# A change to a kernel

A Trainium2 kernel in raw Bass. Each change is traced through the code before it is run; then its result is given, and at the end why.

## The inputs

From the reference program:

~~~python
kernel_name = 'mk_gnn_ffn_d1_gnn_r32_958f5f'
~~~

The reference program's inputs, by name, type and shape:

~~~text
x: float32 [3125, 256]
src: int32 [50000]
dst: int32 [50000]
edge_attr_5: float32 [50000, 5]
node_type_19: int32 [3125]
L0_gnn_Wk: float32 [19, 256, 192]
L0_gnn_bk: float32 [19, 192]
L0_gnn_Wq: float32 [19, 256, 192]
L0_gnn_bq: float32 [19, 192]
L0_gnn_Wv: float32 [19, 256, 192]
L0_gnn_bv: float32 [19, 192]
L0_gnn_Wa: float32 [19, 512, 256]
L0_gnn_ba: float32 [19, 256]
L0_gnn_gamma: float32 [19, 256]
L0_gnn_beta: float32 [19, 256]
L0_gnn_w_time: float32 [32]
L0_gnn_b_time: float32 [32]
L0_ffn_gate_w: float32 [256, 16]
L0_ffn_gate_b: float32 [16]
L0_ffn_w1: float32 [16, 256, 512]
L0_ffn_b1: float32 [16, 512]
L0_ffn_w2: float32 [16, 512, 256]
L0_ffn_b2: float32 [16, 256]
L0_ffn_gamma: float32 [256]
L0_ffn_beta: float32 [256]
~~~

## The kernel

This version passes the check below. Parts that the changes do not touch are left out, as marked.

~~~python
from contextlib import ExitStack
import concourse.bass as bass
from concourse import mybir
P = 128
F32 = mybir.dt.float32
BF16 = mybir.dt.bfloat16
I32 = mybir.dt.int32
ALU = mybir.AluOpType
ACT = mybir.ActivationFunctionType
AX_X = mybir.AxisListType.X
RMAX = bass.bass_isa.ReduceOp.max
NODES = 3125
EDGES = 50000
TILES = -(-NODES // P)
TYPES = 19
IN = 256
KC = IN // P
PROJ = 192
TD = 32
HEADS = 4
DK = 56
HD = HEADS * DK
HEAD_SCALE = 1.0 / 56.0 ** 0.5
EPS = 1e-5
WCOLS = 2 * PROJ + DK
ROW = 2 * HD
EXPERTS = 16
FF = 512
FC = FF // P
EC = 400
HG = 20
C = 4
BLOCKS = 2 * TILES
WIN = 8
WCOL = WIN * C
GMAX = -(-(2 * EDGES // C + BLOCKS + 4 * WIN) // 16) * 16
UNITS = EC // 4
# ... lines 38 to 43 stand in the diff
ROUND = 1.5 * 2.0 ** 23
TWO_PI = 6.283185307179586
PEN = -1e30
MINIT = -1e20
SUMW = HEADS * (DK + 1)
PVW = SUMW + TD
PAY = 5
PCOL = 2 * C
PW = 3 * TD
# ... lines 53 to 55 left out
class Chain:
    def __init__(self, eng, sem):
        self.eng, self.sem, self.base, self.n = eng, sem, 0, 0
    def mark(self, ins):
        ins.then_inc(self.sem, 1)
        self.n += 1
    def wait(self, n=None):
        self.eng.wait_ge(self.sem, self.base + (self.n if n is None else n))
    def link(self, ins):
        self.mark(ins)
        self.wait()
    def at(self, base):
        self.base, self.n = base, 0
def build(nc, cst, ids, attr, x, types, types_col, Wk, Wv, Wq, bk, bv, bq, Wa, ba, gb, wt, bt,
          gate_w, gate_b, ew, b2, fgb, out):
    with ExitStack() as ctx:
        def sb(name, shape, dt=F32):
            return ctx.enter_context(nc.sbuf_tensor(name, shape, dt))
        def sem(name):
            return ctx.enter_context(nc.semaphore(name))
        ell = nc.dram_tensor("ell", [GMAX * C * P, PAY], F32, kind="Internal").ap()
        kv = nc.dram_tensor("kv", [TILES * P + 1, ROW], F32, kind="Internal").ap()
        order = nc.dram_tensor("order", [TCOLS * P, 1], I32, kind="Internal").ap()
        rows_in, agg_rows, out_rows = (nc.dram_tensor(n, [TILES * P + 1, IN], F32, kind="Internal").ap()
# ... lines 80 to 92 stand in the diff
        lnv = sb("lnv", [P, 6, TILES])
        mean, rstd = lnv[:, 0, :], lnv[:, 5, :]
        acc_all = sb("acc", [P, BLOCKS, PVW])
        acc = acc_all[:, :, 0:SUMW].rearrange("p b (h d) -> p b h d", h=HEADS)
        esum = acc_all[:, :, SUMW:PVW]
        ones_sq = sb("ones_sq", [P, P])
        zero = sb("zero", [P, 16 * C * PAY])
        dummy = sb("hold_in", [P, 4])
        init_done = sb("init_done", [P, 1])
        ones = sb("ones", [P, TILES])
        ones_row = sb("ones_row", [1, P])
        node_of = sb("node_of", [P, TCOLS], I32)
        tile_type = sb("tile_type", [P, TT])
        tile_type_i = sb("tile_type_i", [P, TT], I32)
        pairs_i = sb("pairs_i", [P, 1], I32)
        place_i = sb("place_i", [P, TILES], I32)
        row_i = sb("row_i", [P, TILES], I32)
        type_i = sb("type_i", [P, TILES], I32)
        idx_in, idx_out = ([sb(f"{n}{b}", [P, 1], I32) for b in range(2)] for n in ("idx_in", "idx_out"))
        rows_g = [sb(f"rows_g{b}", [P, IN]) for b in range(2)]
        rows_t = [sb(f"rows_t{b}", [P, KC, P]) for b in range(2)]
        rows_o = [sb(f"rows_o{b}", [P, ROW]) for b in range(2)]
        oh_tile = [sb(f"oh_tile{b}", [P, P]) for b in range(2)]
        accflat = acc_all[:, :, :].rearrange("p a b -> p (a b)")
        ARENA = 26600
        arena = sb("arena", [P, ARENA])
# ... lines 119 to 121 left out
            def take(self, *shape, dt=F32):
                n = 1
                for s in shape:
                    n *= s
                words = n if dt != BF16 else (n + 1) // 2
                v = arena[:, self.at:self.at + words]
                self.at += words
                assert self.at <= ARENA, self.at
                if dt != F32:
                    v = v.bitcast(dt)
                if len(shape) == 2:
                    v = v.rearrange("p (a b) -> p a b", a=shape[0])
                elif len(shape) == 3:
                    v = v.rearrange("p (a b c) -> p a b c", a=shape[0], b=shape[1])
                elif len(shape) == 4:
                    v = v.rearrange("p (a b c d) -> p a b c d", a=shape[0], b=shape[1], c=shape[2])
                return v
        bank = [ctx.enter_context(nc.psum_tensor(f"bank{i}", [P, 512], F32)) for i in range(8)]
        s1 = Arena()
        ids_i = s1.take(2, EC, dt=I32)
        tmp_i = s1.take(2, EC, dt=I32)
        idf = s1.take(2, EC)
        hif = s1.take(2, EC)
        lohb = s1.take(2, EC, 2, dt=BF16)
        lof = s1.take(2, EC)
        pay = s1.take(2, EC, PAY)
        pay_i = pay.bitcast(I32)
        ohl = s1.take(2, HG, P, dt=BF16)
        ohh = s1.take(2, HG, TILES + 1, dt=BF16)
        identb = s1.take(P, dt=BF16)
        lohs = s1.take(2, 4, 2, dt=BF16)
        oht = s1.take(2, 4, P)
        junk = s1.take(4, P)
        ohhf = s1.take(4, TILES)
        selp = s1.take(4, 2, TILES)
        selv = s1.take(4, 2)
        rank = s1.take(4)
        rtot = s1.take(4)
        rank_i = s1.take(4, dt=I32)
        quad_i = s1.take(4, dt=I32)
        quad = s1.take(4)
        padp = s1.take(4)
        slotf = s1.take(4)
        slot = s1.take(2, 4, dt=I32)
        stage = s1.take(2, 4, PAY)
        stage_i = stage.bitcast(I32)
# ... lines 168 to 173 stand in the diff
        fillf = s1.take(4)
# ... lines 175 to 180 stand in the diff
        at_q = s2.at
        q_rest = s2.take(KC, TYPES, PROJ - DK)
        b_kvq = s2.take(WCOLS)
        bq_rest = s2.take(PROJ - DK)
        so_at = [EC * TILES]
        def so(*shape):
            n = shape[0] * (shape[1] if len(shape) > 1 else 1)
            v = accflat[:, so_at[0]:so_at[0] + n]
# ... lines 189 to 196 left out
        tnum_i = so(TYPES).bitcast(I32)
# ... lines 198 to 202 left out
        payw_i = payw.bitcast(I32)
# ... lines 204 to 211 left out
        idx = [s3.take(C, dt=I32) for _ in range(4)]
# ... lines 213 to 226 left out
        agg = s4.take(TILES, IN)
        inv = s4.take(BLOCKS, HEADS)
# ... lines 229 to 233 left out
        xn2 = accflat[:, 0:TILES * IN].rearrange("p (t n) -> p t n", t=TILES)
# ... lines 235 to 251 left out
        items_i = items.bitcast(I32)
        item_of = s5.take(MCOLS, 3)
        item_of_i = item_of.bitcast(I32)
        place5 = s5.take(PICKS)
        hi5 = s5.take(PICKS)
        place5_i = s5.take(PICKS, dt=I32)
        num5 = s5.take(4, EXPERTS)
        num5_i = s5.take(EXPERTS, dt=I32)
        first_i = s5.take(EXPERTS + 1, dt=I32)
        firstf = s5.take(EXPERTS + 1)
        pairs5_i = s5.take(1, dt=I32)
        so_at[0] = TILES * IN
        sel = so(PICKS, EXPERTS)
        sel1, sel2 = sel[:, 0:TILES, :], sel[:, TILES:PICKS, :]
# ... lines 266 to 272 stand in the diff
            s_g3 s_pvc s_ptp s_ptc s_pang s_rnd s_pen s_e0 s_pool3 s_sc0 s_sc1 s_agg s_init s_dvf s_dvs s_xn
            s_last s_w40 s_w41 s_w4m s_gb s_typ4 s_oht4 s_bn s_xraw s_gbp s_z4 s_x5 s_tp5 s_t5 s_w5 s_gps s_lg
            s_xn2 s_e5 s_e5d s_we0 s_we1 s_o5 s_dv4""".split()
        S = {n: sem(n) for n in names}
        passes = [{n: sem(f"s_{n}_{name}") for n in ("idx_in", "idx_out", "in0", "in1", "turned", "rows", "onehot",
# ... lines 278 to 282 left out
        GROUPS = EC // HG
# ... lines 284 to 287 left out
        def chunk_total(eng):
            return eng.value_load(start_i[0:1, BLOCKS:BLOCKS + 1], min_val=BLOCKS, max_val=GMAX - 48)
# ... lines 290 to 303 left out
        def flat(ap):
            return ap.rearrange("p o n -> p (o n)")
        @block.sync
        def _(sp):
# ... lines 308 to 311 left out
            sp.dma_start(type_i[:, :], types_col).then_inc(S["s_types"], 16)
# ... lines 313 to 315 left out
            for k in range(2):
                sp.dma_start(kv[0:1, HD * k:HD * k + HD], zero[0:1, 0:HD]).then_inc(S["s_kvz"], 16)
# ... lines 318 to 329 left out
            for k in range(KC):
                sp.dma_start(w_kvq[:, k, :, 0:PROJ], Wk[:, k, :, :]).then_inc(S["s_w"], 16)
                sp.dma_start(w_kvq[:, k, :, PROJ:2 * PROJ], Wv[:, k, :, :]).then_inc(S["s_w"], 16)
                sp.dma_start(w_kvq[:, k, :, 2 * PROJ:WCOLS], Wq[:, k, :, 0:DK]).then_inc(S["s_w"], 16)
                sp.dma_start(q_rest[:, k, :, :], Wq[:, k, :, DK:PROJ]).then_inc(S["s_w"], 16)
            sp.dma_start(b_kvq[0:TYPES, 0:PROJ], bk).then_inc(S["s_w"], 16)
            sp.dma_start(b_kvq[0:TYPES, PROJ:2 * PROJ], bv).then_inc(S["s_w"], 16)
            sp.dma_start(b_kvq[0:TYPES, 2 * PROJ:WCOLS], bq[:, 0:DK]).then_inc(S["s_w"], 16)
            sp.dma_start(bq_rest[0:TYPES, :], bq[:, DK:PROJ]).then_inc(S["s_w"], 16)
# ... lines 339 to 342 left out
            pairs = tile_pairs(sp)
            kvq, outp = passes[0:2]
            for b in range(2):
                sp.wait_ge(kvq[f"put{b}"], 16 * pairs)
# ... lines 347 to 352 stand in the diff
            sp.dma_start(wtb[:, 1, :], bt.to_broadcast([P, TD])).then_inc(S["s_wt"], 16)
            def window(w, at):
                sp.dma_start(payw[:, at, :].rearrange("p (i c) w -> p i (c w)", c=C),
                             ell_win[w, :, :, :].rearrange("o p i w -> (o p) i w")).then_inc(S["s_payw"], 16)
            for w in range(RING - 1):
                if w:
                    sp.wait_ge(S["s_payw"], 16 * w)
                window(slice(w, w + 1), slice(w * WCOL, (w + 1) * WCOL))
# ... lines 361 to 367 left out
                sp.wait_ge(S["s_pen"], pieces_done)
                sp.wait_ge(S["s_idx"], indices_done)
                sp.wait_ge(S["s_payw"], loaded)
                window(bass.ds(w_at, 1), bass.ds(at, WCOL))
            sp.wait_ge(S["s_last"], 1)
            sp.wait_ge(S["s_pool3"], 1)
            sp.wait_ge(S["s_payw"], 16 * ((total + WIN - 1) // WIN + 2))
            for k in range(KC):
                sp.dma_start(w_out[:, k, :, :], Wa[:, k, :, :]).then_inc(s_w4[k], 16)
                if k:
                    sp.wait_ge(S["s_w4m"], 1)
                sp.dma_start(w_low, Wa[:, KC + k, :, :]).then_inc(s_w4[k], 16)
            sp.dma_start(b_out[0:TYPES, :], ba).then_inc(S["s_gb"], 16)
# ... lines 381 to 386 stand in the diff
            sp.dma_start(agg, out_rows[1:, :].rearrange("(t p) n -> p t n", p=P)).then_inc(S["s_od"], 16)
            sp.wait_ge(outp["product"], 2 * pairs)
            sp.dma_start(xraw, x.rearrange("(t p) n -> p t n", p=P)).then_inc(S["s_xraw"], 16)
            sp.wait_ge(S["s_z4"], TILES)
# ... lines 391 to 393 left out
            sp.dma_start(fgb_sb, fgb.to_broadcast([P, 2 * IN])).then_inc(S["s_w5"], 16)
# ... lines 395 to 400 left out
            sp.dma_start(rows_in[1:, :].rearrange("(t p) n -> p t n", p=P), xn2).then_inc(S["s_xw"], 16)
            sp.wait_ge(S["s_scat5"], 16 * PICKS)
# ... lines 403 to 405 left out
            with sp.Fori(1, EXPERTS // 2, 1) as e:
                for b in range(2):
                    done = sp.value_load(first_i[0:1, bass.ds(2 * e + b - 1, 1)], min_val=1, max_val=MT)
                    sp.wait_ge(S["s_outs5"], done)
# ... lines 410 to 413 left out
            for k, half in enumerate((moe, moe2)):
                sp.dma_start(half, picked[1 + k * TILES * P:1 + (k + 1) * TILES * P, :]
                             .rearrange("(t p) n -> p t n", p=P)).then_inc(S["s_po"], 16)
            out_t = out.rearrange("(t p) n -> t p n", p=P)
            with sp.Fori(0, TILES, 1) as t:
                sp.wait_ge(S["s_o5"], t + 1)
                sp.dma_start(out_t[bass.ds(t, 1), :, :].rearrange("o p n -> (o p) n"), flat(xn[:, bass.ds(t, 1), :]))\
# ... lines 421 to 423 left out
        def _(pool):
            pool.memset(dummy[:, :], 0.0).then_inc(S["s_hold"], 1)
            def hold(n):
                pool.wait_ge(S["s_hold"], n)
                pool.tensor_tensor(dummy[:, 0:1], dummy[:, 1:2], dummy[:, 2:3], ALU.add).then_inc(S["s_hold"], 1)
            pool.wait_ge(S["s_order"], 1)
            pool.wait_ge(S["s_full"], 16)
            hold(1)
            for t in range(TILES):
                pool.indirect_dma_start(
                    out=order, out_offset=bass.IndirectOffsetOnAxis(ap=place_i[:, t:t + 1], axis=0),
                    in_=row_i[:, t:t + 1], in_offset=None, bounds_check=TCOLS * P - 1,
                    oob_is_err=False).then_inc(S["s_scat"], 16)
# ... lines 437 to 443 stand in the diff
                hold(2 + l * (UNITS + 1))
                with pool.Fori(0, UNITS // 2, 1) as i:
                    for b in range(2):
                        pool.wait_ge(S["s_slot"], 2 * i + b + 1 + l * UNITS)
                        hold(2 * i + b + 3 + l * (UNITS + 1))
                        for c in range(4):
                            pool.indirect_dma_start(
                                out=ell, out_offset=bass.IndirectOffsetOnAxis(ap=slot[:, b, c:c + 1], axis=0),
                                in_=stage[:, b, c, :], in_offset=None, bounds_check=GMAX * C * P - 1,
                                oob_is_err=False).then_inc(s_sc[b], 16)
            def by_type(sems, table_in, table_out, width, held, pairs, source_in, source_out, last_out, given=0):
                def fetch(j, b, first=False):
# ... lines 456 to 460 left out
                    hold(held(j))
                    pool.indirect_dma_start(
                        out=rows_g[b][:, :], out_offset=None, in_=table_in,
                        in_offset=bass.IndirectOffsetOnAxis(ap=idx_in[b][:, 0:1], axis=0),
                        bounds_check=TILES * P, oob_is_err=False).then_inc(sems[f"in{b}"], 16)
                def put(j, b, first=False):
# ... lines 467 to 471 left out
                    hold(held(j + 2) + 1)
                    pool.indirect_dma_start(
                        out=table_out, out_offset=bass.IndirectOffsetOnAxis(ap=idx_out[b][:, 0:1], axis=0),
                        in_=rows_o[b][:, 0:width], in_offset=None, bounds_check=last_out,
# ... lines 476 to 481 left out
                with pool.Fori(1, pairs, 1) as h:
# ... lines 483 to 485 left out
                for b in range(2):
                    pool.wait_ge(sems[f"in{b}"], 16 * (pairs + 1))
                    pool.wait_ge(sems[f"put{b}"], 16 * pairs)
                hold(held(2 * pairs + 2))
            def held_from(base):
                return lambda j: base + j if isinstance(j, int) and j < 2 else base + 2 * j - 2
            pool.wait_ge(S["s_full"], 32)
            pool.wait_ge(S["s_rin"], 16)
            pool.wait_ge(S["s_kvz"], 16 * 5)
            HELD2 = 2 + 2 * (UNITS + 1)
# ... lines 496 to 502 stand in the diff
                                 .rearrange("p c o -> p (c o)")).then_inc(S["s_idx"], 1)
                pool.wait_ge(S["s_idx"], g + 1)
                hold(g + HELD)
                for c in range(C):
                    pool.indirect_dma_start(
                        out=rows[:, j * C + c, :], out_offset=None, in_=kv,
                        in_offset=bass.IndirectOffsetOnAxis(ap=idx[j][:, c:c + 1], axis=0)).then_inc(s_g[j], 16)
# ... lines 510 to 513 left out
            rounds = (total + 5) // 4
            with pool.Fori(1, rounds, 1) as h:
                for j in range(4):
                    pool.wait_ge(S["s_pvd"], 4 * h + j - 2)
                    pool.wait_ge(s_g[j], 16 * C * h)
                    gather(4 * h + j, j)
            for j in range(4):
# ... lines 521 to 528 stand in the diff
            hold(HELD4 + 4 * pairs + 3)
            for t in range(PICKS):
                pool.indirect_dma_start(
                    out=dispatch, out_offset=bass.IndirectOffsetOnAxis(ap=place5_i[:, t:t + 1], axis=0),
                    in_=items_i[:, t, :], in_offset=None, bounds_check=MCOLS * P - 1,
                    oob_is_err=False).then_inc(S["s_scat5"], 16)
            pool.wait_ge(S["s_full"], 64)
            pool.wait_ge(S["s_xw"], 16)
            word = lambda k: lambda j: item_of_i[:, bass.ds(j, 1), k]
            by_type(passes[2], rows_in, picked, IN, held_from(HELD4 + 4 * pairs + 4), expert_pairs(pool),
                    word(0), word(1), PICKS * P, given=2)
        @block.scalar
        def _(act):
# ... lines 542 to 556 left out
            def by_type(sems, pieces):
# ... lines 558 to 563 left out
                def give(j, b, first=False):
# ... lines 565 to 567 left out
                    for to, at, n in pieces:
                        last = act.copy(rows_o[b][:, to:to + n], bank[3 + b][:, at:at + n])
                    last.then_inc(sems["out"], 1)
# ... lines 571 to 603 left out
            def embed_rows(g, j):
# ... lines 605 to 607 left out
                for k in range(2):
                    act.copy(rows[:, j * C:(j + 1) * C, HD * k + PROJ:HD * k + HD], src).then_inc(S["s_gap"], 1)
            def exponentials(g, b):
# ... lines 611 to 615 left out
                act.copy(pv[b][:, 0:C, SUMW:PVW], emb[:, bass.ds((g % (2 * WIN)) * C, C), 0, :]).then_inc(S["s_e0"], 1)
# ... lines 617 to 664 left out
            def hidden_out(j, b, e, eb):
                act.wait_ge(s_we[eb], 16 * (e + 1))
                act.wait_ge(passes[2]["product"], j + 1)
                for f in range(FC):
                    act.activation(ht[:, b, f, :], bank[3][:, f * P:(f + 1) * P], ACT.Relu,
                                   bias=wexp[:, eb, EW - FC + f:EW - FC + f + 1]).then_inc(S["s_relu5"], 1)
# ... lines 671 to 676 left out
        def _(pe):
            pe.wait_ge(S["s_cnt"], 1)
            pe.matmul(bank[0][:, 0:TILES * TYPES], tri, oh_node.rearrange("p t y -> p (t y)"), start=True, stop=True)
            pe.matmul(bank[1][:, 0:TILES * TYPES], ones_sq[:, :], oh_node.rearrange("p t y -> p (t y)"),
                      start=True, stop=True).then_inc(S["s_cntp"], 1)
            pe.wait_ge(S["s_order"], 1)
            def counts(n, b, l, first=False):
# ... lines 684 to 686 left out
                for c in range(HG):
                    last = pe.matmul(bank[b][:, c * TILES:(c + 1) * TILES], ohl[:, b, c, :],
                                     ohh[:, b, c, 0:TILES], start=True, stop=True)
                last.then_inc(S["s_hps"], 1)
            def places(i, b, l):
                n = 2 * i + b + 1 + l * UNITS
                pe.wait_ge(S["s_rows"], n)
                for c in range(4):
                    pe.matmul(bank[2 + b][:, c * P:(c + 1) * P], lohs[:, b, c, 0:1].to_broadcast([P, P]),
                              identb, start=True, stop=True)
                for c in range(4):
                    pe.matmul(bank[4 + b][:, c * P:(c + 1) * P], lohs[:, b, c, 0:1].to_broadcast([P, P]),
                              identb, start=True, stop=False)
                    last = pe.matmul(bank[4 + b][:, c * P:(c + 1) * P], lohs[:, b, c, 1:2].to_broadcast([P, P]),
                                     identb, start=False, stop=True)
                last.then_inc(S["s_copy"], 1)
                pe.wait_ge(S["s_oht"], n)
                for c in range(4):
                    pe.matmul(bank[6 + b][:, (2 * c) * TILES:(2 * c + 1) * TILES], oht[:, b, c, :],
                              flat(excl[:, bass.ds((2 * i + b) * 4 + c, 1), :]), start=True, stop=True)
                    last = pe.matmul(bank[6 + b][:, (2 * c + 1) * TILES:(2 * c + 2) * TILES], oht[:, b, c, :],
                                     base, start=True, stop=True)
                last.then_inc(S["s_pg"], 1)
            for l in range(2):
                for b in range(2):
                    counts(b, b, l, l == 0)
# ... lines 713 to 718 stand in the diff
            def by_type(sems, weights, bias, width):
                def turn(j, b, first=False):
                    pe.wait_ge(sems[f"in{b}"], 16 * (j // 2 + 1))
                    if not first:
                        pe.wait_ge(sems["rows"], j)
                    for k in range(KC):
                        last = pe.transpose(bank[2][:, k * P:(k + 1) * P], rows_g[b][:, k * P:(k + 1) * P], ident)
                    last.then_inc(sems["turned"], 1)
                def product(j, b, first=False):
                    kind = pe.value_load(tile_type_i[0:1, bass.ds(j, 1)], min_val=0, max_val=TYPES - 1)
# ... lines 729 to 734 left out
                    for k in range(KC):
                        last = pe.matmul(to, rows_t[b][:, k, :], weights[:, k, bass.ds(kind, 1), :]
                                         .rearrange("p o n -> p (o n)"), start=False, stop=(k == KC - 1))
                    last.then_inc(sems["product"], 1)
# ... lines 739 to 743 left out
                pairs = tile_pairs(pe)
                with pe.Fori(1, pairs, 1) as h:
# ... lines 746 to 748 left out
            def pass_out(sems):
                pairs = tile_pairs(pe)
                return (sems["rows"], 2 * pairs + 1), (sems["out"], 2 * pairs)
# ... lines 752 to 759 left out
            def piece_angles(i):
# ... lines 761 to 763 left out
                for k in range(2):
                    last = pe.matmul(bank[3 + k][:, 0:C * PW], piecet[0:PCOL * PAY, :],
                                     embw[0:PCOL * PAY, k * C:(k + 1) * C, :, :].rearrange("p c k d -> p (c k d)"),
                                     start=True, stop=True)
                last.then_inc(S["s_pang"], 1)
            def chunk(g, b):
                pe.wait_ge(S["s_pvd"], g + 2)
                pe.wait_ge(S["s_e0"], g + 1)
                for c in range(C):
                    last = pe.matmul(bank[b][:, 0:PVW], ident, pv[b][:, c, :], start=(c == 0), stop=(c == C - 1))
                last.then_inc(s_pa[b], 1)
# ... lines 775 to 795 left out
            def turn5(t, b):
                pe.wait_ge(S["s_x5"], t + 1)
                for k in range(KC):
                    last = pe.transpose(bank[b][:, k * P:(k + 1) * P], xt5[:, b, k * P:(k + 1) * P], ident)
                last.then_inc(S["s_tp5"], 1)
# ... lines 801 to 813 left out
            pe.wait_ge(S["s_cnt5"], 1)
            for k in range(2):
                picks = sel[:, k * TILES:(k + 1) * TILES, :].rearrange("p t y -> p (t y)")
                pe.matmul(bank[k][:, 0:TILES * EXPERTS], tri, picks, start=True, stop=True)
                last = pe.matmul(bank[5 + k][:, 0:TILES * EXPERTS], ones_sq[:, :], picks, start=True, stop=True)
            last.then_inc(S["s_cntp5"], 1)
            moe_pass = passes[2]
            def turn(j, b, first=False):
# ... lines 822 to 824 left out
                for k in range(KC):
                    last = pe.transpose(bank[2][:, k * P:(k + 1) * P], rows_g[b][:, k * P:(k + 1) * P], ident)
                last.then_inc(moe_pass["turned"], 1)
            def expert_tile(j, b, e, eb):
                turn(j + 1, 1 - b)
                pe.wait_ge(s_we[eb], 16 * (e + 1))
                for f in range(FC):
                    for k in range(KC):
                        last = pe.matmul(bank[3][:, f * P:(f + 1) * P], wexp[:, eb, k * FF + f * P:k * FF + (f + 1) * P],
                                         rows_t[b][:, k, :], start=(k == 0), stop=(k == KC - 1))
                last.then_inc(moe_pass["product"], 1)
# ... lines 836 to 838 left out
                for f in range(FC):
                    pe.wait_ge(S["s_relu5"], FC * j + f + 1)
                    last = pe.matmul(to, ht[:, b, f, :], wexp[:, eb, KC * FF + f * IN:KC * FF + (f + 1) * IN],
                                     start=False, stop=(f == FC - 1))
                last.then_inc(S["s_outs5"], 1)
            pe.wait_ge(S["s_ready5"], 1)
# ... lines 845 to 847 left out
        def _(dve):
# ... lines 849 to 857 left out
            dve.wait_ge(S["s_types"], 16)
            dve.wait_ge(S["s_con"], 16)
            ch.link(dve.tensor_copy(type_f, type_i[:, :]))
            dve.tensor_tensor(oh_node, iota[:, 0:TYPES].unsqueeze(1).to_broadcast([P, TILES, TYPES]),
                              type_f.unsqueeze(2).to_broadcast([P, TILES, TYPES]), ALU.is_equal).then_inc(S["s_cnt"], 1)
            ch.mark(dve.tensor_scalar(tgrid, iota[:, 0:TT], float(P), None, ALU.mult))
            ch.mark(dve.tensor_scalar(place, iota[:, 0:TILES], float(P), 1.0, ALU.mult, ALU.add))
            ch.wait()
            ch.mark(dve.tensor_scalar(row_i[:, :], place, pidx, None, ALU.add))
            dve.wait_ge(S["s_cntp"], 1)
# ... lines 868 to 875 left out
            flat2 = lambda v: v.rearrange("p y t -> p (y t)")
# ... lines 877 to 895 left out
            dve.tensor_copy(place_i[:, :], place).then_inc(S["s_order"], 1)
# ... lines 897 to 908 left out
            ch.wait()
# ... lines 910 to 920 left out
            def slots(u, b, l, first=False):
# ... lines 922 to 924 left out
                dve.tensor_scalar(oht[:, b, :, :], bank[2 + b][:, :].rearrange("p (c n) -> p c n", c=4), pidx, None,
                                  ALU.is_equal).then_inc(S["s_oht"], 1)
# ... lines 927 to 934 left out
                ch.link(dve.tensor_tensor(selp, bank[6 + b][:, 0:8 * TILES].rearrange("p (c k b) -> p c k b", c=4, k=2),
                                          ohhf.unsqueeze(2).to_broadcast([P, 4, 2, TILES]), ALU.mult))
                ch.link(dve.tensor_reduce(selv, selp, AX_X, ALU.add))
                ch.mark(dve.tensor_tensor(rtot, rank, selv[:, :, 0], ALU.add))
                ch.link(dve.tensor_scalar(padp, hif[:, l, at], float(TILES), PAD_SLOT, ALU.is_ge, ALU.mult))
                ch.link(dve.tensor_copy(rank_i, rtot))
                dve.tensor_scalar(quad_i, rank_i, 2, None, ALU.logical_shift_right).then_inc(S["s_dvf"], 1)
# ... lines 942 to 944 left out
                dve.scalar_tensor_tensor(slotf, quad, float((P - 1) * C), rtot, ALU.mult, ALU.add)\
# ... lines 946 to 954 left out
            for l in range(2):
# ... lines 956 to 961 left out
                with dve.Fori(0, TILES, 1) as t:
                    dve.tensor_tensor_scan(excl[:, :, bass.ds(t, 1)].rearrange("p e o -> p (e o)"),
                                           ones[:, 0:1].to_broadcast([P, EC]),
# ... lines 965 to 973 stand in the diff
                ch.link(dve.tensor_scalar(chunks_i, maxdeg, float(C - 1), None, ALU.add))
                ch.link(dve.tensor_scalar(chunks_i, chunks_i, 2, None, ALU.logical_shift_right))
                ch.link(dve.tensor_copy(chunks, chunks_i))
                ch.link(dve.tensor_scalar(chunks, chunks, 1.0, None, ALU.max))
                o = l * TILES
                ch.link(dve.tensor_tensor_scan(startf[:, o + 1:o + TILES + 1], ones[:, :], chunks,
                                               startf[:, o:o + 1], ALU.mult, ALU.add))
# ... lines 981 to 990 stand in the diff
                    ch.mark(dve.tensor_copy(fills_i[:, 2:3], fills_i[:, 1:2]))
                    ch.link(dve.memset(fills_i[:, 0:1], 0))
                dve.tensor_copy(fillf[:, 2:3], fillf[:, 1:2]).then_inc(S["s_start"], 1)
                row_parts(0, 0, l)
                k0 = ch.base + ch.n
# ... lines 996 to 998 left out
                per = ch.base + ch.n - k0
# ... lines 1000 to 1008 left out
            def ln_rest(k):
                me, mo, ve, vo = (stats[:, :, j] for j in (1, 4, 2, 5))
                ch.mark(dve.tensor_tensor(lnv[:, 0, :], me, mo, ALU.add))
                ch.mark(dve.tensor_tensor(lnv[:, 1, :], me, mo, ALU.subtract))
# ... lines 1013 to 1021 left out
            with dve.Fori(0, TILES, 1) as t:
                dve.bn_stats(flat(stats[:, bass.ds(t, 1), :]), flat(xn[:, bass.ds(t, 1), :])).then_inc(S["s_dvs"], 1)
            dve.wait_ge(S["s_dvs"], TILES)
            ln_rest(1)
            with dve.Fori(0, TILES, 1) as t:
                tl, ti = flat(xn[:, bass.ds(t, 1), :]), bass.ds(t, 1)
                dve.tensor_scalar(tl, tl, mean[:, ti], rstd[:, ti], ALU.subtract, ALU.mult).then_inc(S["s_xn"], 1)
# ... lines 1029 to 1031 left out
            for j in range(3):
                n = min(DK, PROJ - DK - j * DK)
                ch.mark(dve.tensor_tensor(q[:, :, :, 0:n], q[:, :, :, 0:n], q_rest[:, :, :, j * DK:j * DK + n], ALU.add))
                ch.link(dve.tensor_tensor(qb[:, 0:n], qb[:, 0:n], bq_rest[0:TYPES, j * DK:j * DK + n], ALU.add))
            dve.memset(init_done[:, :], 0.0).then_inc(S["s_fold"], 1)
            def by_type(sems):
                def one_hot(j, b, first=False):
                    if not first:
                        dve.wait_ge(sems["product"], j - 1)
                    dve.tensor_scalar(oh_tile[b][0:TYPES, :], tile_type[0:TYPES, bass.ds(j, 1)]
                                      .to_broadcast([TYPES, P]), pidx[0:TYPES, :], None,
                                      ALU.is_equal).then_inc(sems["onehot"], 1)
                for b in range(2):
                    one_hot(b, b, True)
                pairs = tile_pairs(dve)
                with dve.Fori(1, pairs, 1) as h:
                    for b in range(2):
                        one_hot(2 * h + b, b)
                for b in range(2):
                    dve.wait_ge(sems[f"put{b}"], 16 * pairs)
                dve.wait_ge(sems["rows"], 2 * pairs + 1)
# ... lines 1053 to 1059 stand in the diff
            ch.mark(dve.memset(esum[:, :, :], 0.0))
            ch.mark(dve.memset(rows[:, 3 * C:4 * C, :], 0.0))
            ch.mark(dve.memset(roundc, ROUND))
            ch.mark(dve.memset(piece, 0.0))
# ... lines 1064 to 1066 left out
            ch.wait()
            ch.mark(dve.memset(rescale, 1.0))
            ch.link(dve.tensor_scalar(wtb, wtb, 1.0 / TWO_PI, None, ALU.mult))
            for k, emb_part in enumerate((embw, embb)):
                words = (embsel[:, 0:3 * PCOL].rearrange("p (c k) -> p c k", c=PCOL) if k == 0
                         else embsel[:, 3 * PCOL:4 * PCOL].unsqueeze(2).to_broadcast([P, PCOL, 3]))
                ch.mark(dve.tensor_tensor(emb_part, words.unsqueeze(3).to_broadcast([P, PCOL, 3, TD]),
                                          wtb[:, k, :].unsqueeze(1).unsqueeze(1).to_broadcast([P, PCOL, 3, TD]),
                                          ALU.mult))
            ch.wait()
# ... lines 1077 to 1083 left out
            def angles(i):
# ... lines 1085 to 1088 left out
                dve.tensor_scalar(penal[:, at], payw_i[:, bass.ds((i % (RING * WIN // 2)) * PCOL, PCOL), 0], 0.0, PEN,
                                  ALU.is_equal, ALU.mult).then_inc(S["s_pen"], 1)
# ... lines 1091 to 1105 left out
            def chunk(g, b, own, prev2):
# ... lines 1107 to 1111 left out
                c3.wait(1)
# ... lines 1113 to 1115 left out
                c3.wait(2)
                dve.wait_ge(S["s_ex"], g + 1)
                c3.mark(dve.tensor_reduce(att[b][:, 0:C, :], prod, AX_X, ALU.add))
                c3.wait(3)
                c3.link(dve.tensor_tensor(att[b][:, 0:C, :], att[b][:, 0:C, :],
                                          penal[:, at].unsqueeze(2).to_broadcast([P, C, HEADS]), ALU.add))
                c3.link(dve.tensor_reduce(att[1 - b][:, C, :], att[b].rearrange("p c h -> p h c"), AX_X, ALU.max))
                dve.tensor_tensor(ex[b], att[b], att[1 - b][:, C, :].unsqueeze(1).to_broadcast([P, C + 1, HEADS]),
                                  ALU.subtract).then_inc(S["s_ex"], 1)
# ... lines 1125 to 1129 left out
                c3.wait(6)
                c3.mark(add(prev2, b))
            def values_before(g, b):
                dve.wait_ge(S["s_pe"], g + 1)
                vals = rows[:, bass.ds(((g + 3) % 4) * C, C), HD:ROW].rearrange("p c (h d) -> p c h d", h=HEADS)
                dve.tensor_tensor(pvh[b][:, 0:C, :, 0:DK], vals, pvh[b][:, 0:C, :, DK].unsqueeze(3)
                                  .to_broadcast([P, C, HEADS, DK]), ALU.mult).then_inc(S["s_pvd"], 1)
# ... lines 1137 to 1142 left out
            before, before2 = (dve.alloc_register(n) for n in ("block_before", "block_before2"))
            dve.reg_mov(before, 0)
            dve.reg_mov(before2, 0)
            with dve.Fori(0, 2, 1) as l:
# ... lines 1147 to 1153 stand in the diff
                        c3.mark(dve.memset(att[b][:, C, :], MINIT))
                    c3.mark(dve.tensor_scalar(qe[:, :, 0:DK - TD], own[:, 0:DK - TD].unsqueeze(1)
                                              .to_broadcast([P, C, DK - TD]), 0.0, None, ALU.add))
                    with dve.Fori(lo, hi, 1) as g:
                        prev2 = dve.snap(before2, min_val=0, max_val=BLOCKS - 1)
                        marks = dve.snap(g * PER + (blk + 1) * 3, min_val=3, max_val=GMAX * PER)
                        for b in range(2):
                            with (dve.Else() if b else dve.If(g % 2 == 0)):
                                c3.at(marks)
                                chunk(g, b, own, prev2)
                                assert c3.n == PER, c3.n
                        dve.reg_mov(before2, before)
                        dve.reg_mov(before, blk)
            prev2 = dve.snap(before2, min_val=0, max_val=BLOCKS - 1)
            for b in range(2):
                with (dve.Else() if b else dve.If(total % 2 == 0)):
                    c3.at(total * PER + BLOCKS * 3)
# ... lines 1171 to 1173 left out
                    c3.wait()
                    fold(prev2, b, (total + 2) % 4)
                    c3.wait()
                    values_before(total, 1 - b)
                    dve.wait_ge(s_pa[1 - b], (total + 1) // 2 + 1)
                    c3.wait()
                    fold(BLOCKS - 1, 1 - b, (total + 3) % 4)
# ... lines 1181 to 1187 left out
            dve.wait_ge(S["s_dv3"], total * PER + BLOCKS * 3 + 4)
            dve.wait_ge(S["s_pool3"], 1)
            ch.mark(dve.tensor_scalar(inv, acc[:, :, :, DK], 1e-16, None, ALU.add))
            dve.memset(init_done[:, :], 0.0).then_inc(S["s_last"], 1)
# ... lines 1192 to 1201 stand in the diff
            dve.wait_ge(S["s_typ4"], 16)
            dve.wait_ge(S["s_w4m"], KC)
            ch.link(dve.tensor_copy(typrow4, typrow4_i))
            def one_hot4(t):
                dve.tensor_scalar(oh_type4[0:TYPES, :], typrow4[0:TYPES, bass.ds(t * P, P)], pidx[0:TYPES, :], None,
                                  ALU.is_equal).then_inc(S["s_oht4"], 1)
            by_type(passes[1])
            c4 = Chain(dve, S["s_dv4"])
            dve.wait_ge(S["s_od"], 16)
            ch.link(dve.tensor_tensor(xn[:, :, :], agg, xn[:, :, :], ALU.add))
            with dve.Fori(0, TILES, 1) as t:
                dve.bn_stats(flat(stats[:, bass.ds(t, 1), :]), flat(xn[:, bass.ds(t, 1), :])).then_inc(S["s_bn"], 1)
# ... lines 1214 to 1217 left out
            def scale4(t, first=False):
# ... lines 1219 to 1222 left out
                tl, ti = flat(xn[:, bass.ds(t, 1), :]), bass.ds(t, 1)
                c4.link(dve.tensor_scalar(ln4[:, 0, :], tl, mean[:, ti], rstd[:, ti], ALU.subtract, ALU.mult))
# ... lines 1225 to 1228 left out
                dve.bn_stats(flat(stats[:, ti, :]), tl).then_inc(S["s_z4"], 1)
# ... lines 1230 to 1236 left out
            def tile_in5(t, b, first=False):
# ... lines 1238 to 1242 left out
                dve.tensor_scalar(flat(xn2[:, ti, :]), flat(xn[:, ti, :]), mean[:, ti], rstd[:, ti],
                                  ALU.subtract, ALU.mult).then_inc(S["s_xn2"], 1)
# ... lines 1245 to 1270 left out
            dve.memset(init_done[:, :], 0.0).then_inc(S["s_cnt5"], 1)
            dve.tensor_tensor(top[:, 2, :], top[:, 1, :], top[:, 0, :], ALU.subtract).then_inc(S["s_e5"], 1)
# ... lines 1273 to 1281 left out
            dve.wait_ge(S["s_cntp5"], 1)
# ... lines 1283 to 1285 left out
            ch.wait()
# ... lines 1287 to 1307 left out
            ch.wait()
# ... lines 1309 to 1320 left out
            dve.memset(init_done[:, :], 0.0).then_inc(S["s_order5"], 1)
            dve.wait_ge(S["s_order5"], 1)
            dve.memset(init_done[:, :], 0.0).then_inc(S["s_ready5"], 1)
            dve.wait_ge(S["s_full"], 64)
            def weighted(j, b, e, eb):
                dve.wait_ge(S["s_outs5"], j + 1)
# ... lines 1327 to 1330 left out
            dve.wait_ge(S["s_po"], 32)
            ch.link(dve.tensor_tensor(moe, moe, moe2, ALU.add))
            ch.link(dve.tensor_tensor(moe, moe, xn2, ALU.add))
            with dve.Fori(0, TILES, 1) as t:
                dve.bn_stats(flat(stats[:, bass.ds(t, 1), :]), flat(moe[:, bass.ds(t, 1), :])).then_inc(S["s_bn"], 1)
# ... lines 1336 to 1387 left out
~~~

## The check

Each version is built for the chip and then run in the instruction-level simulator with its race detector on. The run must end, and the outputs must be finite and agree with the reference within bounds. A version can fail by a data race, a semaphore race, a deadlock, NaN or inf, wrong values, a read of memory that it has not written, or a refusal by the build. The simulator fills memory that was never written with NaN and refuses most reads of bytes that still belong to an earlier tile.

## Change 1, to the kernel above

~~~diff
--- before.py
+++ after.py
@@ -38,6 +38,8 @@
 TT = 2 * ((TILES + TYPES) // 2)
 TCOLS = TT + 2
 PICKS = 2 * TILES
+CLASSES = 64
+CLASS_TILES = 512 // CLASSES - 1
 MT = PICKS + EXPERTS
 MCOLS = MT + 2
 PAD_SLOT = 1.3e7
@@ -80,13 +82,16 @@
                                        for n in ("rows_in", "agg_rows", "out_rows"))
         dispatch = nc.dram_tensor("dispatch", [MCOLS * P, 3], I32, kind="Internal").ap()
         picked = nc.dram_tensor("picked", [PICKS * P + 1, IN], F32, kind="Internal").ap()
+        qs_rows = nc.dram_tensor("qs_rows", [BLOCKS * P, DK], F32, kind="Internal").ap()
+        acc_rows = nc.dram_tensor("acc_rows", [BLOCKS * P, PVW], F32, kind="Internal").ap()
         ell_fill = ell.rearrange("(n p r) w -> n p (r w)", p=P, r=16 * C)
         ell_win = ell.rearrange("(n i p c) w -> n p i (c w)", i=WIN, p=P, c=C)
         con = sb("con", [P, 3 * P + 1 + 4 * PCOL])
         ident, iota, tri, pidx = con[:, 0:P], con[:, P:2 * P], con[:, 2 * P:3 * P], con[:, 3 * P:3 * P + 1]
         embsel = con[:, 3 * P + 1:]
         xn = sb("xn", [P, TILES, IN])
-        qs = sb("qs", [P, TILES, DK])
+        qs2 = sb("qs2", [P, BLOCKS, DK])
+        order_i = sb("order_i", [P, BLOCKS], I32)
         start_i = sb("start_i", [P, BLOCKS + 1], I32)
         fills_i = sb("fills_i", [P, 4], I32)
         stats = sb("stats", [P, TILES, 6])
@@ -168,6 +173,7 @@
         base = s1.take(TILES)
         deg = s1.take(TILES)
         maxdeg = s1.take(TILES)
+        deg_sorted = s1.take(TILES)
         chunks_i = s1.take(TILES, dt=I32)
         chunks = s1.take(TILES)
         startf = s1.take(BLOCKS + 1)
@@ -175,6 +181,21 @@
         at_hist = s1.at
         hist = s1.take(EC, TILES)
         attr_sb = arena[:, at_hist:at_hist + EC * 5].rearrange("p (e w) -> p e w", w=5)
+        h_at = [at_hist]
+        def over_counts(a, b):
+            v = arena[:, h_at[0]:h_at[0] + a * b].rearrange("p (a b) -> p a b", a=a)
+            h_at[0] += a * b
+            return v
+        oh_class = over_counts(TILES, CLASSES)
+        ccount = over_counts(CLASSES, TILES)
+        cscan = over_counts(CLASSES, TILES)
+        cbefore = over_counts(TILES, CLASSES)
+        oh_tile_of = over_counts(TILES, TILES)
+        tile_work = over_counts(TILES, TILES)
+        node_class, place_r, tile_r, start_diff = (over_counts(1, TILES)[:, 0, :] for _ in range(4))
+        tile_ri = over_counts(1, TILES)[:, 0, :].bitcast(I32)
+        assert h_at[0] <= at_hist + EC * TILES
+        qs = accflat[:, 0:TILES * DK].rearrange("p (t d) -> p t d", d=DK)
         excl = accflat[:, 0:EC * TILES].rearrange("p (e b) -> p e b", b=TILES)
         s2 = Arena()
         w_kvq = s2.take(KC, TYPES, WCOLS)
@@ -266,7 +287,7 @@
         ecount = so(EXPERTS, PICKS + 1)
         escan = so(EXPERTS, PICKS + 1)
         ebefore = so(PICKS, EXPERTS)
-        names = """s_relu5 s_outs5 s_ready5 s_xw s_po s_cnt5 s_cntp5 s_order5 s_scat5 s_types s_cnt s_cntp s_order
+        names = """s_cls s_clsp s_qput s_qs2 s_accw s_accg s_aggs s_relu5 s_outs5 s_ready5 s_xw s_po s_cnt5 s_cntp5 s_order5 s_scat5 s_types s_cnt s_cntp s_order
             s_full s_scat s_nodes s_rin s_fold s_qs s_aggd s_aggw s_od s_con s_ids s_attr s_x s_wt s_w s_out
             s_dve s_ln s_sq s_zero s_oh s_hps s_hcp s_deg s_mdeg s_start s_rows s_copy s_oht s_pg s_slot s_hold
             s_fill s_kvz s_log s_payw s_idx s_gap s_ang s_emb s_ex s_pe s_pvd s_dv3 s_pa0 s_pa1 s_g0 s_g1 s_g2
@@ -347,6 +368,8 @@
             for at, lo, n in ((PROJ, 0, TD), (HD + PROJ, TD, DK - TD)):
                 sp.dma_start(qs[:, :, lo:lo + n], kv[1:, at:at + n].rearrange("(t p) n -> p t n", p=P))\
                     .then_inc(S["s_qs"], 16)
+            sp.wait_ge(S["s_qput"], 16 * BLOCKS)
+            sp.dma_start(qs2[:, :, :], qs_rows.rearrange("(b p) d -> p b d", p=P)).then_inc(S["s_qs2"], 16)
             total = chunk_total(sp)
             sp.wait_ge(kvq["product"], 2 * pairs)
             sp.dma_start(wtb[:, 0, :], wt.to_broadcast([P, TD])).then_inc(S["s_wt"], 16)
@@ -381,6 +404,8 @@
             sp.dma_start(gb_sb[0:TYPES, :], gb).then_inc(S["s_gb"], 16)
             sp.dma_start(typrow4_i, types.to_broadcast([P, TILES * P])).then_inc(S["s_typ4"], 16)
             sp.wait_ge(S["s_aggd"], 1)
+            sp.dma_start(acc_rows.rearrange("(b p) d -> p b d", p=P), acc_all[:, :, :]).then_inc(S["s_accw"], 16)
+            sp.wait_ge(S["s_aggs"], 1)
             sp.dma_start(agg_rows[1:, :].rearrange("(t p) n -> p t n", p=P), agg).then_inc(S["s_aggw"], 16)
             for b in range(2):
                 sp.wait_ge(outp[f"put{b}"], 16 * pairs)
@@ -437,7 +462,7 @@
             pairs = tile_pairs(pool)
             for l in range(2):
                 pool.wait_ge(S["s_deg"], l + 1)
-                pool.partition_all_reduce(maxdeg, deg, P, RMAX).then_inc(S["s_mdeg"], 1)
+                pool.partition_all_reduce(maxdeg, deg_sorted, P, RMAX).then_inc(S["s_mdeg"], 1)
                 pool.wait_ge(S["s_start"], l + 1)
                 hi = pool.value_load(fills_i[0:1, 2 * l + 1:2 * l + 2], min_val=1, max_val=GMAX // 16)
                 pool.wait_ge(S["s_fill"], 16 * hi)
@@ -496,7 +521,13 @@
             total = chunk_total(pool)
             node = lambda j: node_of[:, bass.ds(j, 1)]
             by_type(passes[0], rows_in, kv, ROW, held_from(HELD2), pairs, node, node, TILES * P)
-            HELD = HELD2 + 4 * pairs + 3
+            pool.wait_ge(S["s_qs"], 32)
+            hold(HELD2 + 4 * pairs + 3)
+            for b in range(BLOCKS):
+                pool.indirect_dma_start(
+                    out=qs_rows, out_offset=bass.IndirectOffsetOnAxis(ap=order_i[:, b:b + 1], axis=0),
+                    in_=qs[:, b % TILES, :], in_offset=None).then_inc(S["s_qput"], 16)
+            HELD = HELD2 + 4 * pairs + 4
             def gather(g, j):
                 pool.wait_ge(S["s_payw"], 16 * (g // WIN + 1))
                 pool.tensor_copy(idx[j], payw_i[:, bass.ds((g % (RING * WIN)) * C, C), 0:1]
@@ -521,8 +552,14 @@
                 pool.wait_ge(s_g[j], 16 * C * rounds)
             hold(HELD + 4 * rounds)
             pool.memset(dummy[:, 3:4], 0.0).then_inc(S["s_pool3"], 1)
+            pool.wait_ge(S["s_accw"], 16)
+            hold(HELD + 4 * rounds + 1)
+            for b in range(BLOCKS):
+                pool.indirect_dma_start(
+                    out=acc_all[:, b, :], out_offset=None, in_=acc_rows,
+                    in_offset=bass.IndirectOffsetOnAxis(ap=order_i[:, b:b + 1], axis=0)).then_inc(S["s_accg"], 16)
             pool.wait_ge(S["s_aggw"], 16)
-            HELD4 = HELD + 4 * rounds + 1
+            HELD4 = HELD + 4 * rounds + 2
             by_type(passes[1], agg_rows, out_rows, IN, held_from(HELD4), pairs, node, node, TILES * P)
             pool.wait_ge(S["s_order5"], 1)
             pool.wait_ge(S["s_full"], 48)
@@ -713,6 +750,14 @@
                 with pe.Fori(1, GROUPS // 2, 1) as i:
                     for b in range(2):
                         counts(2 * i + b, b, l)
+                pe.wait_ge(S["s_cls"], l + 1)
+                for k in range(4):
+                    tiles = slice(k * CLASS_TILES, min(TILES, (k + 1) * CLASS_TILES))
+                    picks = oh_class[:, tiles, :].rearrange("p t y -> p (t y)")
+                    n = (tiles.stop - tiles.start) * CLASSES
+                    pe.matmul(bank[k][:, 0:n], tri, picks, start=True, stop=True)
+                    last = pe.matmul(bank[4 + k][:, 0:n], ones_sq[:, :], picks, start=True, stop=True)
+                last.then_inc(S["s_clsp"], 1)
                 with pe.Fori(0, UNITS // 2, 1) as i:
                     for b in range(2):
                         places(i, b, l)
@@ -965,9 +1010,40 @@
                                            hist[:, :, bass.ds(t, 1)].rearrange("p e o -> p (e o)"),
                                            0.0, ALU.mult, ALU.add).then_inc(S["s_agg"], 1)
                 dve.wait_ge(S["s_agg"], TILES * (l + 1))
-                dve.tensor_copy(deg, excl[:, EC - 1, :]).then_inc(S["s_deg"], 1)
-                dve.wait_ge(S["s_deg"], l + 1)
+                ch.link(dve.tensor_copy(deg, excl[:, EC - 1, :]))
                 ch.link(dve.tensor_tensor(excl, excl, hist, ALU.subtract))
+                ch.link(dve.tensor_scalar(node_class, deg, float(CLASSES - 1), None, ALU.min))
+                ch.link(dve.tensor_scalar(node_class, node_class, -1.0, float(CLASSES - 1), ALU.mult, ALU.add))
+                dve.tensor_tensor(oh_class, iota[:, 0:CLASSES].unsqueeze(1).to_broadcast([P, TILES, CLASSES]),
+                                  node_class.unsqueeze(2).to_broadcast([P, TILES, CLASSES]), ALU.is_equal)\
+                    .then_inc(S["s_cls"], 1)
+                dve.wait_ge(S["s_cls"], l + 1)
+                dve.wait_ge(S["s_clsp"], l + 1)
+                parts = [(k, slice(k * CLASS_TILES, min(TILES, (k + 1) * CLASS_TILES))) for k in range(4)]
+                counted = lambda n_, at_: bank[n_][:, 0:(at_.stop - at_.start) * CLASSES]
+                for k, at in parts:
+                    ch.mark(dve.tensor_copy(ccount[:, :, at], counted(4 + k, at).rearrange("p (t y) -> p y t", y=CLASSES)))
+                ch.wait()
+                ch.link(dve.tensor_tensor_scan(flat2(cscan), ones_sq[:, 0:1].to_broadcast([P, CLASSES * TILES]),
+                                               flat2(ccount), 0.0, ALU.mult, ALU.add))
+                ch.link(dve.tensor_tensor(ccount, cscan, ccount, ALU.subtract))
+                for k, at in parts:
+                    ch.mark(dve.tensor_tensor(cbefore[:, at, :], counted(k, at).rearrange("p (t y) -> p t y", y=CLASSES),
+                                              ccount[:, :, at].rearrange("p y t -> p t y"), ALU.add))
+                ch.wait()
+                ch.link(dve.tensor_tensor(cbefore, cbefore, oh_class, ALU.mult))
+                ch.link(dve.tensor_reduce(place_r, cbefore, AX_X, ALU.add))
+                ch.mark(dve.tensor_scalar(order_i[:, l * TILES:(l + 1) * TILES], place_r, float(l * TILES * P), None,
+                                          ALU.add))
+                ch.link(dve.tensor_copy(tile_ri, place_r))
+                ch.link(dve.tensor_scalar(tile_ri, tile_ri, 7, None, ALU.logical_shift_right))
+                ch.link(dve.tensor_copy(tile_r, tile_ri))
+                squared = [P, TILES, TILES]
+                ch.link(dve.tensor_tensor(oh_tile_of, iota[:, 0:TILES].unsqueeze(1).to_broadcast(squared),
+                                          tile_r.unsqueeze(2).to_broadcast(squared), ALU.is_equal))
+                ch.link(dve.tensor_tensor(tile_work, oh_tile_of, deg.unsqueeze(2).to_broadcast(squared), ALU.mult))
+                dve.tensor_reduce(deg_sorted, tile_work.rearrange("p t u -> p u t"), AX_X, ALU.max)\
+                    .then_inc(S["s_deg"], 1)
                 dve.wait_ge(S["s_mdeg"], l + 1)
                 if l == 0:
                     ch.mark(dve.memset(startf[:, 0:1], 0.0))
@@ -981,10 +1057,13 @@
                 ch.mark(dve.tensor_copy(start_i[:, o:o + TILES + 1], startf[:, o:o + TILES + 1]))
                 ch.mark(dve.tensor_scalar(fillf[:, 1:2], startf[:, o + TILES:o + TILES + 1],
                                           float(15 + l * 24), None, ALU.add))
-                ch.link(dve.tensor_scalar(base, startf[:, o:o + TILES], float(C * P), None, ALU.mult))
-                ch.mark(dve.tensor_scalar(fillf[:, 0:1], pidx, float(C), None, ALU.mult))
+                ch.mark(dve.tensor_tensor(start_diff, startf[:, o:o + TILES], iota[:, 0:TILES], ALU.subtract))
+                ch.link(dve.tensor_scalar(place_r, place_r, float(C), None, ALU.mult))
+                ch.link(dve.tensor_tensor(tile_work, oh_tile_of, start_diff.unsqueeze(1).to_broadcast(squared),
+                                          ALU.mult))
+                ch.link(dve.tensor_reduce(base, tile_work, AX_X, ALU.add))
+                ch.link(dve.scalar_tensor_tensor(base, base, float(C * P), place_r, ALU.mult, ALU.add))
                 ch.link(dve.tensor_copy(fills_i[:, 2 * l + 1:2 * l + 2], fillf[:, 1:2]))
-                ch.mark(dve.tensor_scalar(base, base, fillf[:, 0:1], None, ALU.add))
                 ch.link(dve.tensor_scalar(fills_i[:, 2 * l + 1:2 * l + 2], fills_i[:, 2 * l + 1:2 * l + 2], 4, None,
                                           ALU.logical_shift_right))
                 if l == 0:
@@ -1053,7 +1132,7 @@
                 dve.wait_ge(sems["in0"], 16 * (pairs + 1))
                 dve.wait_ge(sems["in1"], 16 * (pairs + 1))
             by_type(passes[0])
-            dve.wait_ge(S["s_qs"], 32)
+            dve.wait_ge(S["s_qs2"], 16)
             dve.wait_ge(S["s_xn"], TILES)
             dve.wait_ge(S["s_wt"], 32)
             ch.mark(dve.memset(acc[:, :, :, :], 0.0))
@@ -1147,7 +1226,7 @@
                 with dve.Fori(0, TILES, 1) as tile:
                     blk = l * TILES + tile
                     lo, hi = chunk_range(dve, blk)
-                    own = flat(qs[:, bass.ds(tile, 1), :])
+                    own = flat(qs2[:, bass.ds(blk, 1), :])
                     dve.wait_ge(S["s_ex"], lo + 1)
                     c3.at(lo * PER + blk * 3)
                     for b in range(2):
@@ -1192,10 +1271,12 @@
             ch.wait()
             ch.link(dve.reciprocal(inv, inv))
             mean_v = acc[:, :, :, 0:DK]
-            ch.mark(dve.tensor_tensor(agg[:, :, HD:IN], esum[:, 0:TILES, :], esum[:, TILES:BLOCKS, :], ALU.add))
-            ch.link(dve.tensor_tensor(mean_v, mean_v, inv.unsqueeze(3).to_broadcast([P, BLOCKS, HEADS, DK]), ALU.mult))
+            dve.tensor_tensor(mean_v, mean_v, inv.unsqueeze(3).to_broadcast([P, BLOCKS, HEADS, DK]), ALU.mult)\
+                .then_inc(S["s_aggd"], 1)
+            dve.wait_ge(S["s_accg"], 16 * BLOCKS)
+            ch.link(dve.tensor_tensor(agg[:, :, HD:IN], esum[:, 0:TILES, :], esum[:, TILES:BLOCKS, :], ALU.add))
             dve.tensor_tensor(agg[:, :, 0:HD].rearrange("p t (h d) -> p t h d", h=HEADS), mean_v[:, 0:TILES],
-                              mean_v[:, TILES:BLOCKS], ALU.add).then_inc(S["s_aggd"], 1)
+                              mean_v[:, TILES:BLOCKS], ALU.add).then_inc(S["s_aggs"], 1)
             for k in range(KC):
                 dve.wait_ge(s_w4[k], 32)
                 dve.tensor_tensor(w_out[:, k, :, :], w_out[:, k, :, :], w_low, ALU.add).then_inc(S["s_w4m"], 1)
~~~

### Trace

1. The hunks in order.
 - Constants: `CLASSES` = 64, `CLASS_TILES` = 512//64 - 1 = 7.
 - DRAM `qs_rows` [6400, 56] and `acc_rows` [6400, 260] appear. SBUF `qs` goes, and `qs2` [P, 50, 56] and `order_i` [P, 50] come.
 - Arena s1: `deg_sorted` (25 words). Views over `hist`: `oh_class`, `ccount`, `cscan`, `cbefore`, `oh_tile_of`, `tile_work` and small rows. `qs` becomes a view of `accflat`.
 - Seven semaphores: `s_cls s_clsp s_qput s_qs2 s_accw s_accg s_aggs`.
 - SP: `qs2` load after `s_qput`. `acc_rows` store after `s_aggd`, `agg_rows` store after `s_aggs`.
 - Pool: all-reduce reads `deg_sorted`. 50 scatters of `qs`, 50 gathers into `acc_all`, and the constants in `HELD` and `HELD4` each one higher.
 - PE: class counts into banks 0-7, between counts and places.
 - DVE: the degree sort, new `base`, wait on `s_qs2`, `own` from `qs2`, and the aggregation split around `s_accg`.

2. Space, in bytes per partition. con 1668, xn 25600, qs2 11200, order_i 200, start_i 204, fills_i 16, stats 600, lnv 600, acc 50·260·4 = 52000: 92088. ones_sq 512, zero 1280, dummy 16, init_done 4, ones 100, ones_row 512: 94512. node_of 184, tile_type pair 352, pairs_i 4, three index rows 300, four idx 16: 95368. rows_g 2048, rows_t 2048, rows_o 3584, oh_tile 1024, arena 106400: 210472. The Trainium skill's SBUF page leaves about 208 KiB after the descriptor scratch. It fits by about 2,400 bytes, and small rounding does not use that up. The s1 total against `ARENA` cannot be formed, but its growth is 25 words.

3. The overlay: 4·1600 + 2·625 + 4·25 + 25 = 7775 words, against `EC * TILES` = 10000. Is `hist` still needed? Its last read is the linked `excl` subtract, before `node_class` is written. The l = 1 counts on PE come after all l = 0 places, and those wait on `s_rows` and `s_oht`, which DVE raises after `base` is done. New `hist` data, made from those counts, therefore follows the overlay's last use.

4. PE class counts: k = 0, 1, 2 cover 7 tiles, 448 columns. k = 3 covers tiles 21..24, 256 columns. Each fits in one 2 KiB bank. `tri` and `ones_sq` are SBUF fp32 operands. PE waits for `s_cls` = l+1, raised after DVE's `s_agg` wait, when `hist` is complete. DVE reads the banks after `s_clsp` and before `row_parts`, so places cannot overwrite them first. The evacuation of bank 4+b in the previous pass lies in omitted lines.

5. Sort arithmetic: class 63 - min(deg, 63) gives descending order. The scan over (y, t) minus itself is exclusive, and `tri` adds the order across partitions; whether `tri` is strict is set in an input not printed. `place_r` spans 0..3199 if strict. `tile_ri = place >> 7`. For u, `deg_sorted` takes the maximum of deg over nodes in sorted tile u, and the Pool all-reduce completes it. `deg_sorted` is rewritten in l = 1 only after `s_mdeg` of l = 0.

6. New `base` = (start_u - u)·512 + 4·place = start_u·512 + 4·(place - 128u). This is the old formula with the sorted row. The largest is about 25000·512 = 12.8M, below 2^24. `order_i` and `tile_ri` read `place_r` before it is scaled by C. The removed `fillf[:, 0:1]` write fed only the removed base addition among printed lines.

7. `qs` over `excl`: SP writes it after `put` of pass 0, which depends on PE products issued after the last places. The PSUM and TensorE pages give program-order completion for matmuls. Scatter of block 0 sends node (p, 0) to row `order_i[p, 0]`; block 49 sends tile 24 to 3200 + place. SP waits `s_qput` = 800 before `qs2`, and DVE zeroes `acc` only after `s_qs2` = 16. Could the scatter's source be cleared early? No, `dve.wait_ge(S["s_qs2"], 16)` closes it. Pool reaches the scatter after its pass 0, with `s_qs` = 32 already issued by SP, so this exchange makes no cycle.

8. Holds: pass 0 ends with HELD2+4·pairs+2, the new hold is +3, gathers start at +4. Later, HELD+4·rounds, then +1, then `HELD4` = +2. Consecutive.

9. Attention reads `qs2[:, blk]`, in the same sorted order as the slots. Afterwards gather b restores `acc_all[p, b]` from row `order_i[p, b]`. The round trip is right in data. Whether it can start depends on three engines.

10. DVE at the aggregation: the `mean_v` product raises `s_aggd` to 1. Then `dve.wait_ge(S["s_accg"], 16 * BLOCKS)` needs 800. After it come `agg`, `s_aggs`, and only then `for k in range(KC)`: wait `s_w4[k]` = 32, add `w_low`, raise `s_w4m`.

11. Pool: `pool.wait_ge(S["s_accw"], 16)` stands before the 50 gathers. These are the only printed increments of `s_accg`, and they total exactly 16·50 = 800. Pool has raised nothing towards it before that wait.

12. SP: who raises `s_accw`? Only the store of `acc_all` into `acc_rows`. In SP's program it stands after the weight loop and after the loads of `b_out`, `gb_sb` and `typrow4_i`. With KC = 2 the loop runs thus:
 - k = 0: load `w_out[:, 0]`, then `w_low`; `s_w4[0]` reaches 32.
 - k = 1: load `w_out[:, 1]`, then `if k: sp.wait_ge(S["s_w4m"], 1)`, before overwriting `w_low`.

13. Does anything else raise `s_w4m`? DVE's later `dve.wait_ge(S["s_w4m"], KC)` expects 2, exactly the two increments of its own loop. The first lies behind the `s_accg` wait. At k = 1 `s_w4m` is therefore 0.

14. Can SP get past that wait because `s_w4[0]` is already 32? No: the DVE add that consumes it is behind `s_accg` in DVE's own stream. The cycle is SP on `s_w4m` ≥ 1, DVE on `s_accg` ≥ 800, Pool on `s_accw` ≥ 16, and back to SP's unissued store. Before the change DVE computed `agg` without waiting on SP and went straight to the `w_low` additions, so SP's wait was satisfied.

15. The cycle lies in program order and does not depend on timing or data. The earlier places show no fault in the printed lines; what remains open is the bank 4+b reader, `tri` and the s1 total. The run should get through sorting and attention, then stop at the output-weight load, with the outputs never stored. The forecast is a deadlock between SP, DVE and Pool.

Verdict before the run: it deadlocks (chance of passing: 3 in 100).

### Result

The version deadlocked.

~~~text
DeadlockException: Deadlock detected!
simulate(): machine quiescent with 12 timeline(s) still parked — deadlock:
  Core 0: SP waits for DVE, DVE waits for PL, PL waits for SP.
  The program has branches, so an instruction said to be still to come may never run.
  Core 0: SP is stuck at I-240 (DMACopy, kernel.py:402): s_w4m (Sem188) is 0 and must be >= 1. DVE I-5856 (TensorTensor, kernel.py:1282) would add 1, but comes 2 instructions after I-5852, where DVE is stuck; 1 more instruction would add to it.
  Core 0: DVE is stuck at I-5852 (TensorTensor, kernel.py:1277): s_accg (Sem105) is 0 and must be >= 800. PL I-1185 (DMACopy, kernel.py:558) would add 16, but comes 3 instructions after I-1180, where PL is stuck; 49 more instructions would add to it.
  Core 0: PL is stuck at I-1180 (RegisterAlu, just before kernel.py:453): s_accw (Sem104) is 0 and must be >= 16. SP I-245 (D
~~~

## Trying a fix

Steps 10 to 14 found this fault: SP is stuck on `s_w4m` 0 of 1, DVE on `s_accg` 0 of 800, Pool on `s_accw` 0 of 16. The message is cut at SP I-245. The store behind `s_aggd` must precede SP's weight loop.

~~~diff
--- before.py
+++ after.py
@@ -396,4 +396,6 @@
             sp.wait_ge(S["s_pool3"], 1)
             sp.wait_ge(S["s_payw"], 16 * ((total + WIN - 1) // WIN + 2))
+            sp.wait_ge(S["s_aggd"], 1)
+            sp.dma_start(acc_rows.rearrange("(b p) d -> p b d", p=P), acc_all[:, :, :]).then_inc(S["s_accw"], 16)
             for k in range(KC):
                 sp.dma_start(w_out[:, k, :, :], Wa[:, k, :, :]).then_inc(s_w4[k], 16)
@@ -404,6 +406,4 @@
             sp.dma_start(gb_sb[0:TYPES, :], gb).then_inc(S["s_gb"], 16)
             sp.dma_start(typrow4_i, types.to_broadcast([P, TILES * P])).then_inc(S["s_typ4"], 16)
-            sp.wait_ge(S["s_aggd"], 1)
-            sp.dma_start(acc_rows.rearrange("(b p) d -> p b d", p=P), acc_all[:, :, :]).then_inc(S["s_accw"], 16)
             sp.wait_ge(S["s_aggs"], 1)
             sp.dma_start(agg_rows[1:, :].rearrange("(t p) n -> p t n", p=P), agg).then_inc(S["s_aggw"], 16)
~~~

Between `s_last` and `s_aggd` the printed DVE lines wait on nothing from SP, so the store can issue, Pool can gather, and DVE reaches the `w_low` additions that SP needs. Counts, holds and space stay as they were. The risk is a fault hidden behind the deadlock: a race of the 50 gathers with a left-out line, or wrong values from the sorted order. The printed ordering and row arithmetic look sound, so a pass is likely. Chance of passing: 86 in 100.

The patched version passed the check.

The pass confirms that with the store ahead of the weight loop the run ends with correct outputs; the patched version was not run on a chip. The patch cures the fault and keeps the whole change. It adds an order that the cure does not need: the weight loads now also wait for `s_aggd`. "must precede SP's weight loop" is too strong: the store need only come before the `s_w4m` wait at k = 1, or DVE's `s_accg` wait could move below its `w_low` additions.

## Why change 1 failed

A wait holds back everything later in its engine's own stream, so a transfer that must release an engine cannot stand behind a wait which that engine satisfies afterwards. The rule follows from the code and the message. Before the change the only SP transfers that DVE waited for between `inv` and the `w_low` additions were the weight loads, and SP could issue those that each addition needed. A chip would hang too: the Trainium skill's page on debugging hangs names an unsatisfiable set of semaphore waits as a cause.

The trace in hindsight. The trace reached the real cause. Steps 10 to 13 decided it, and they hold.

Step 2 is wrong that the s1 total cannot be formed: every `s1.take` is printed, and with `deg_sorted` they come to 24077 words, below `ARENA` = 26600, if the arena starts at 0, which a left-out line sets. Step 4 left the reader of bank 4+b open, step 5 whether `tri` is strict. The deadlock run already shows that the build accepted the sizes. The patched version keeps the sort, the class counts and the two row exchanges unchanged, so its pass shows that the simulator found no race or wrong value there; that settles nothing about the chip.

To carry over. When a change adds a round trip through a DMA queue between two steps of a compute engine, list what that queue must issue before the new transfer, and check that none of its waits needs, directly or through another engine, work the compute engine does after the round trip.
